# Masked multi-head graph attention and a top-two mixture-of-experts feed-forward layer

A Trainium2 kernel in raw Bass, and a series of changes to it. Each change is traced through the code, then its result is given.

The kernel normalizes 1354 rows, runs eight heads of masked attention over tiles of 128 rows, normalizes again and routes each row to two of eight GELU experts. Five engine programs run side by side and are ordered only by named semaphores with running counts. The tensor engine does transposes, and does projections, scores and expert matmuls from fp16 high and low halves; the scalar engine makes the attention's high halves and evaluates `Exp` and `Gelu`; the vector engine makes the attention's low halves and both halves of `ynsp` and `hT`, reduces rows and accumulates into `acc`. Meanwhile the Pool engine builds the mask in `bias`, splits the expert weights through `split_out` into `w_split`, and later scatters and gathers rows, while the sync engine issues most loads and stores. One large `arena` holds the attention buffers first and the expert buffers afterwards, so waits such as those on `acc_done`, `proj_done` and `piece_stored` guard its reuse.

## The inputs

The reference program's inputs, by name, type and shape:

~~~text
x: float32 [1354, 256]
adj: float32 [1354, 1354]
L0_gnn_Wq: float32 [256, 2048]
L0_gnn_Wk: float32 [256, 2048]
L0_gnn_Wv: float32 [256, 2048]
L0_gnn_Wout: float32 [2048, 256]
L0_ffn_Wg: float32 [256, 8]
L0_ffn_bg: float32 [8]
L0_ffn_W1: float32 [8, 256, 1024]
L0_ffn_b1: float32 [8, 1024]
L0_ffn_W2: float32 [8, 1024, 256]
L0_ffn_b2: float32 [8, 256]
~~~

## The kernel

This version passes the check below.

~~~python
from contextlib import ExitStack
import concourse.bass as bass
from concourse import mybir
ALU = mybir.AluOpType
ACT = mybir.ActivationFunctionType
AX = mybir.AxisListType
F32 = mybir.dt.float32
F16 = mybir.dt.float16
I32 = mybir.dt.int32
U32 = mybir.dt.uint32
P = 128
N = 1354
D = 256
H = 8
E = 8
FF = 1024
DT = D // P
FT = FF // P
T = (N + P - 1) // P
TAIL = N - (T - 1) * P
TP = T // 2
NP = T * P
BLOCKS = (2 * N + E * (P - 1)) // P
WIN = N // 8 + 2
PAD = 16
QW = PAD + NP
CH = [(0, 512), (512, 512), (1024, N - 1024)]
PG = [(0, 4), (4, 4), (8, T - 8)]
GROUPS = 15
EPS = 1e-5
S_X = 2.0 ** 8
S_W = 2.0 ** 9
S_Q = 2.0 ** 5
S_V = 2.0 ** 8
S_P = 2.0 ** 12
S_H = 2.0 ** 6
S_LOGIT = S_Q * S_Q * 16.0
S_ACC = S_P * S_V
MASKED = -1.0e6 * S_LOGIT
class Map:
    def __init__(self, arena):
        self.arena, self.at = arena, 0
    def take(self, cols, dt):
        size = 4 if dt in (F32, I32, U32) else 2
        view = self.arena[:, self.at // 2:(self.at + cols * size) // 2]
        self.at += cols * size
        return view if dt == F16 else view.bitcast(dt)
def build(nc, x, adj, Wq, Wk, Wv, Wout, Wg, bg, W1, b1, W2, b2, out, w_split, xs, ys):
    with ExitStack() as ctx:
        def sb(name, shape, dt):
            return ctx.enter_context(nc.sbuf_tensor(name, shape, dt))
        def sem(name):
            return ctx.enter_context(nc.semaphore(name))
        ARENA = 198528 // 2
        arena = sb("arena", [P, ARENA], F16)
        acc = sb("acc", [P, T, D], F32)
        ident = sb("ident", [P, P], F32)
        ident16 = sb("ident16", [P, P], F16)
        wscale = sb("wscale", [P, 1], F32)
        zero = sb("zero", [P, 1], F32)
        b1T = sb("b1T", [P, E * FT], F32)
        sums = sb("sums", [P, T], F32)
        rowmax = sb("rowmax", [P, T], F32)
        chunkmax = sb("chunkmax", [P, 3], F32)
        pool_credit = sb("pool_credit", [P, 1], F32)
        dve_credit = sb("dve_credit", [P, 2], F32)
        shift = sb("shift", [P, 1], F32)
        recip = sb("recip", [P, 1], F32)
        norm = sb("norm", [P, 1], F32)
        stats = sb("stats", [P, T, 6], F32)
        meanvar = sb("meanvar", [P, T, 2], F32)
        std = sb("std", [P, T], F32)
        rstd = sb("rstd", [P, T], F32)
        m = Map(arena)
        wqkv = [m.take(2 * DT * H * D, F16).rearrange("p (s f n) -> p s f n", s=2, f=DT) for _ in range(3)]
        wv_s, wk_s, wq_s = wqkv
        xnT = m.take(2 * DT * NP, F16).rearrange("p (s f n) -> p s f n", s=2, f=DT)
        vT = m.take(2 * DT * QW, F16).rearrange("p (s f n) -> p s f n", s=2, f=DT)
        kT = m.take(2 * DT * QW, F16).rearrange("p (s f n) -> p s f n", s=2, f=DT)
        at_q = m.at
        qT = m.take(2 * DT * QW, F16).rearrange("p (s f n) -> p s f n", s=2, f=DT)
        m2 = Map(arena)
        m2.at = at_q
        xn = m2.take(T * D, F32).rearrange("p (t d) -> p t d", d=D)
        vo = m.take(2 * T * D, F16).rearrange("p (s t d) -> p s t d", s=2, d=D)
        wo_s = m.take(2 * DT * D, F16).rearrange("p (s f n) -> p s f n", s=2, f=DT)
        wo_in = m.take(DT * D, F32).rearrange("p (f n) -> p f n", f=DT)
        bias = m.take(T * N, F32).rearrange("p (t n) -> p t n", n=N)
        logits = m.take(N, F32)
        prob = m.take(NP, F32)
        probT = m.take(2 * NP, F16).rearrange("p (s n) -> p s n", s=2)
        stage = m.take(3 * 1024, F32).rearrange("p (s n) -> p s n", s=3)
        assert m.at <= 2 * ARENA, m.at
        split_out = stage[:, 2, :].bitcast(F16).rearrange("p (s n) -> p s n", s=2)
        b1rows = logits[0:E * FT, 0:P]
        masked = stage[:, 0:2, :].rearrange("p s n -> p (s n)")[:, 0:N]
        f = Map(arena)
        we = f.take(E * 8192, F16).rearrange("p (e n) -> p e n", e=E)
        w1_s = [we[:, :, 2048 * s:2048 * (s + 1)].rearrange("p e (f n) -> p e f n", f=DT) for s in range(2)]
        w2_s = [we[:, :, 4096 + 2048 * s:4096 + 2048 * (s + 1)].rearrange("p e (f n) -> p e f n", f=FT)
                for s in range(2)]
        f_xb = f.take(2 * BLOCKS * D, F16)
        xb = f_xb.bitcast(F32).rearrange("p (j d) -> p j d", d=D)
        ynsp = we[:, E - 1, 0:T * 2 * D].rearrange("p (t s d) -> p t s d", s=2, d=D)
        yn = f.take(T * D, F32).rearrange("p (t d) -> p t d", d=D)
        b2bc = f.take(E * D, F32).rearrange("p (e d) -> p e d", d=D)
        hid = f.take(FF, F32)
        hT = f.take(2 * FF, F16).rearrange("p (s f n) -> p s f n", s=2, f=FT)
        xT = f.take(2 * D, F16).rearrange("p (s f n) -> p s f n", s=2, f=DT)
        wg_sb = f.take(DT * E, F32).rearrange("p (f e) -> p f e", f=DT)
        bgbc = f.take(E, F32)
        glog = f.take(T * E, F32).rearrange("p (t e) -> p t e", e=E)
        top8 = f.take(T * E, F32).rearrange("p (t e) -> p t e", e=E)
        idx8 = f.take(T * E, U32).rearrange("p (t e) -> p t e", e=E)
        idxf = f.take(T * E, F32).rearrange("p (t e) -> p t e", e=E)
        one1 = f.take(T * E, F32).rearrange("p (t e) -> p t e", e=E)
        one2 = f.take(T * E, F32).rearrange("p (t e) -> p t e", e=E)
        chosen = f.take((T + 1) * E, F32).rearrange("p (t e) -> p t e", e=E)
        rowok = f.take((T + 1) * E, F32).rearrange("p (t e) -> p t e", e=E)
        slot_e = f.take(T * E, F32).rearrange("p (t e) -> p t e", e=E)
        pick = f.take(T * E, F32).rearrange("p (t e) -> p t e", e=E)
        slotf = f.take(2 * T, F32).rearrange("p (k t) -> p k t", k=2)
        slot = f.take(2 * T, U32).rearrange("p (k t) -> p k t", k=2)
        gate = f.take(2 * T, F32).rearrange("p (k t) -> p k t", k=2)
        gap = f.take(T, F32)
        expgap = f.take(T, F32)
        den = f.take(T, F32)
        countsi = f.take(E, I32)
        padi = f.take(E, I32)
        padf = f.take(E, F32)
        ends = f.take(E, F32)
        base = f.take(E, F32)
        onesr = f.take(E, F32)
        iota_i = f.take(E, I32)
        iota_f = f.take(E, F32)
        jb_i = f.take(BLOCKS, I32)
        jb_f = f.take(BLOCKS, F32)
        jcmp = f.take(BLOCKS * E, F32).rearrange("p (j e) -> p j e", e=E)
        jexp = f.take(BLOCKS, F32)
        block_expert = f.take(BLOCKS, I32)
        tri = f.take(P, F32)
        ones = f.take(P, F32)
        assert f.at <= 2 * ARENA, f.at
        g = Map(arena)
        back = g.take(2 * T * D, F32).rearrange("p (k t d) -> p k t d", k=2, d=D)
        xb16 = f_xb.rearrange("p (j n) -> p j n", n=2 * D)
        ynT = xb.rearrange("p j d -> p (j d)")[:, 0:DT * NP].rearrange("p (f n) -> p f n", f=DT)
        ps = ctx.enter_context(nc.psum_tensor("ps", [P, 8, 512], F32))
        flat = ps[:, :, :].rearrange("p b n -> p (b n)")
        S_BANK, T_BANK, O_BANK = 0, 3, 6
        xt_bank = ps[:, 0, 0:D].bitcast(F16)
        X_BANK, H_BANK, Y_BANK = 0, 1, 3
        names = """consts_ready x_tail_zero x_loaded b1_loaded stats_done meanvar_done var_done std_done rstd_done
            xn_ready xT_done xT_hi xT_lo b1_done b1_ready w_loaded0 w_loaded1 w_loaded2 w_hi w_lo
            masks_made masks_scaled masks_ready pads_ready prob_zero xs_zeroed
            wo_free wo_loaded wo_hi wo_ready proj_done proj_hi proj_lo
            qk_done logits_done chunkmax_done rowmax_ready shift_ready exp_done t_done p_hi p_lo av_done recip_ready norm_ready acc_done
            stage_free piece_loaded0 piece_loaded1 piece_hi piece_scaled piece_split piece_stored
            x1_ready stats2_done meanvar2_done var2_done std2_done rstd2_done yn_ready base_ready ynT_done ynT_ready ynsp_hi ynsp_lo
            gate_in gate_done glog_ready top8_ready idx_ready idxf_ready gap_ready expgap_ready den_ready gate1_ready
            gate_ready onehot_ready chosen_sum chosen_ready rank_done countsi_ready padi_ready padf_ready ends_ready
            base_e_ready slot_e_ready pick_ready slotf_ready slot_ready jcmp_ready jexp_ready jmin_ready block_expert_ready route_consts
            b2_loaded scattered experts_ready ex_T ex_x ex_h gelu_done ex_h_hi ex_h_lo ex_o ys_ready
            ys_stored mix1 out_ready out_stored""".split()
        s = {n: sem(n) for n in names}
        expert_loaded = [sem(f"expert_loaded{e}") for e in range(E)]
        XB = [(0, 1), (1, BLOCKS)]
        xb_in = [sem(f"xb_in{k}") for k in range(len(XB))]
        gathered = [sem(f"gathered{t}") for t in range(T)]
        def head_start(h):
            return 169 * h + h // 4, PAD - (2 * h - 8 * (h // 4))
        assert N // 8 == 169 and N % 8 == 2
        PAIR = [0, 2, 4]
        def pair(k):
            b = PAIR[k % 3]
            return ps[:, b:b + 2, :].rearrange("p b (j n) -> p (b j) n", j=2)
        def group_io(k, part, c0):
            if 8 <= k < 11:
                a, n = PG[k - 8]
                return vo[:, part, a:a + n, :], pair(k)[:, 0:n, :], S_V / (S_Q * S_W)
            buf = vT if k < 4 else kT if k < 8 else qT
            q = k % 4 if k < 8 else k - 11
            rows = buf[:, part, q // 2, bass.ds(c0, 8 * WIN)].rearrange("p (t b) -> p b t", b=8)
            return rows[:, 4 * (q % 2):4 * (q % 2) + 4, :], pair(k)[:, :, 0:WIN], S_Q / (S_X * S_W)
        def col(buf, t):
            return buf[:, bass.ds(t, 1)]
        def sl(buf, t):
            return buf[:, bass.ds(t, 1), :].rearrange("p t n -> p (t n)")
        W1r = W1.rearrange("e k n -> (e k) n")
        W2r = W2.rearrange("e k n -> (e k) n")
        ADJ = [(0, 1), (1, 5), (5, T - 1), (T - 1, T)]
        adj_in = [sem(f"adj_in{k}") for k in range(len(ADJ))]
        block = ctx.enter_context(nc.Block())
        @block.sync
        def _(sp):
            sp.wait_ge(s["x_tail_zero"], 1)
            sp.dma_start(acc[:, 0:T - 1, :], x[0:(T - 1) * P, :].rearrange("(t p) d -> p t d", p=P)).then_inc(s["x_loaded"], 16)
            sp.dma_start(acc[0:TAIL, T - 1, :], x[(T - 1) * P:N, :]).then_inc(s["x_loaded"], 16)
            sp.dma_start(b1rows, b1.rearrange("e (f p) -> (e f) p", p=P)).then_inc(s["b1_loaded"], 16)
            c = 0
            for w in (Wv, Wk, Wq):
                for ft in range(DT):
                    for half in range(2):
                        if c >= 3:
                            sp.wait_ge(s["w_lo"], c - 2)
                        sp.dma_start(stage[:, c % 3, :], w[ft * P:(ft + 1) * P, half * 1024:(half + 1) * 1024]
                                     ).then_inc(s[f"w_loaded{c % 3}"], 16)
                        c += 1
            sp.wait_ge(s["prob_zero"], 1)
            for j in range(0, BLOCKS, 5):
                k = min(5, BLOCKS - j)
                sp.dma_start(xs[j * P:(j + k) * P, :].rearrange("(j p) d -> p j d", p=P),
                             prob[:, 0:k * D].bitcast(F16).rearrange("p (j d) -> p j d", d=2 * D)).then_inc(s["xs_zeroed"], 16)
            with sp.Fori(0, H) as h:
                sp.wait_ge(s["wo_free"], h + 1)
                sp.dma_start(wo_in, Wout[bass.ds(h * D, D), :].rearrange("(f p) n -> p f n", p=P)).then_inc(s["wo_loaded"], 16)
                for q in range(4):
                    sp.wait_ge(s["stage_free"], h * 4 + q + 1)
                    if q < 2:
                        src = W1r[bass.ds(h * D + q * P, P), :]
                        dst = stage[:, q % 2, :]
                    else:
                        src = W2r[bass.ds(h * FF + (q - 2) * 512, 512), :].rearrange("(f p) n -> p f n", p=P)
                        dst = stage[:, q % 2, :].rearrange("p (f n) -> p f n", n=D)
                    sp.dma_start(dst, src).then_inc(s[f"piece_loaded{q % 2}"], 16)
            sp.wait_ge(s["piece_stored"], 16 * 4 * E)
            sp.wait_ge(s["proj_done"], GROUPS * H)
            for e in range(E):
                if e == 4:
                    sp.wait_ge(s["acc_done"], T * H + 1)
                    sp.dma_start(wg_sb, Wg.rearrange("(f p) e -> p f e", p=P)).then_inc(s["gate_in"], 16)
                    sp.dma_start(bgbc, bg.partition_broadcast(P)).then_inc(s["gate_in"], 16)
                    sp.dma_start(b2bc, b2.partition_broadcast(P)).then_inc(s["b2_loaded"], 16)
                if e == E - 1:
                    sp.wait_ge(s["scattered"], 16 * 2 * T)
                sp.dma_start(we[:, e, :].rearrange("p (k n) -> p k n", k=4), w_split[e * P:(e + 1) * P, :, :]).then_inc(expert_loaded[e], 16)
            for e in range(E):
                sp.wait_ge(expert_loaded[e], 16)
                sp.sem_inc(s["experts_ready"], 1)
            with sp.Fori(0, BLOCKS) as j:
                sp.wait_ge(s["ys_ready"], j + 1)
                sp.dma_start(ys[bass.ds(j * P, P), :], xb[:, bass.ds(j, 1), :].rearrange("p j d -> p (j d)")).then_inc(s["ys_stored"], 16)
            with sp.Fori(0, T - 1) as t:
                sp.wait_ge(s["out_ready"], t + 1)
                sp.dma_start(out[bass.ds(t * P, P), :], acc[:, bass.ds(t, 1), :].rearrange("p t d -> p (t d)")).then_inc(s["out_stored"], 16)
            sp.wait_ge(s["out_ready"], T)
            sp.dma_start(out[(T - 1) * P:N, :], acc[0:TAIL, T - 1, :]).then_inc(s["out_stored"], 16)
            sp.wait_ge(s["out_stored"], 16 * T)
        @block.gpsimd
        def _(pool):
            gp = nc.gpsimd
            gp.memset(ident[:], 0.0).then_inc(s["consts_ready"], 1)
            pool.wait_ge(s["consts_ready"], 1)
            gp.affine_select(out=ident[:], in_=ident[:], compare_op=ALU.not_equal, fill=1.0, base=0,
                             pattern=[[-1, P]], channel_multiplier=1).then_inc(s["consts_ready"], 1)
            pool.wait_ge(s["consts_ready"], 2)
            gp.tensor_scalar(ident16[:], ident[:], 1.0, None, ALU.mult).then_inc(s["consts_ready"], 1)
            gp.memset(wscale[:], S_W).then_inc(s["consts_ready"], 1)
            gp.memset(zero[:], 0.0).then_inc(s["consts_ready"], 1)
            gp.memset(prob, 0.0).then_inc(s["prob_zero"], 1)
            gp.memset(bias[:, T - 1, :], 0.0).then_inc(s["masks_made"], 1)
            for k, (a, b) in enumerate(ADJ):
                if k < len(ADJ) - 1:
                    gp.dma_start(bias[:, a:b, :], adj[a * P:b * P, :].rearrange("(t p) n -> p t n", p=P)).then_inc(adj_in[k], 16)
                else:
                    pool.wait_ge(s["masks_made"], 1)
                    gp.dma_start(bias[0:TAIL, a, :], adj[a * P:N, :]).then_inc(adj_in[k], 16)
            pool.wait_ge(s["w_lo"], 12)
            for k, (a, b) in enumerate(ADJ):
                pool.wait_ge(adj_in[k], 16)
                for t in range(a, b):
                    row = bias[:, t, :]
                    gp.tensor_scalar(masked, row, 0.0, MASKED, ALU.is_equal, ALU.mult).then_inc(s["masks_made"], 1)
                    pool.wait_ge(s["masks_made"], t + 2)
                    gp.tensor_scalar(row, row, 2.0 * S_LOGIT, None, ALU.mult).then_inc(s["masks_scaled"], 1)
                    pool.wait_ge(s["masks_scaled"], t + 1)
                    gp.tensor_tensor(row, row, masked, ALU.add).then_inc(s["masks_ready"], 1)
                    pool.wait_ge(s["masks_ready"], t + 1)
            pool.wait_ge(s["consts_ready"], 5)
            gp.memset(pool_credit[:], 0.0).then_inc(s["stage_free"], 2)
            with pool.Fori(0, E) as e:
                for q in range(4):
                    n = e * 4 + q
                    src = stage[:, q % 2, :]
                    pool.wait_ge(s[f"piece_loaded{q % 2}"], 32 * e + 16 * (q // 2) + 16)
                    gp.tensor_tensor(src, src, wscale[:].to_broadcast([P, 1024]), ALU.mult).then_inc(s["piece_scaled"], 1)
                    pool.wait_ge(s["piece_scaled"], n + 1)
                    gp.tensor_tensor(split_out[:, 0, :], src, zero[:].to_broadcast([P, 1024]), ALU.add).then_inc(s["piece_hi"], 1)
                    pool.wait_ge(s["piece_hi"], n + 1)
                    gp.tensor_tensor(split_out[:, 1, :], src, split_out[:, 0, :], ALU.subtract).then_inc(s["stage_free"], 1)
                    pool.wait_ge(s["stage_free"], n + 3)
                    a, c = 2 * (q // 2), (q % 2) * 1024
                    dst = w_split[bass.ds(e * P, P), a:a + 2, c:c + 1024]
                    gp.dma_start(dst, split_out).then_inc(s["piece_stored"], 16)
                    pool.wait_ge(s["piece_stored"], 16 * n + 16)
            pool.wait_ge(s["acc_done"], T * H + 1)
            pool.wait_ge(s["piece_stored"], 16 * 4 * E)
            gp.memset(chosen, 0.0).then_inc(s["route_consts"], 1)
            gp.memset(rowok, 1.0).then_inc(s["route_consts"], 1)
            gp.memset(tri, 1.0).then_inc(s["route_consts"], 1)
            gp.memset(ones, 1.0).then_inc(s["route_consts"], 1)
            gp.memset(onesr, 1.0).then_inc(s["route_consts"], 1)
            gp.iota(iota_i, pattern=[[1, E]], base=0, channel_multiplier=0).then_inc(s["route_consts"], 1)
            gp.iota(jb_i, pattern=[[P, BLOCKS]], base=0, channel_multiplier=0).then_inc(s["route_consts"], 1)
            pool.wait_ge(s["route_consts"], 7)
            gp.affine_select(out=rowok, in_=rowok, compare_op=ALU.is_ge, fill=0.0, base=N - 1,
                             pattern=[[-P, T + 1], [0, E]], channel_multiplier=-1).then_inc(s["route_consts"], 1)
            gp.affine_select(out=tri, in_=tri, compare_op=ALU.is_ge, fill=0.0, base=-1,
                             pattern=[[1, P]], channel_multiplier=-1).then_inc(s["route_consts"], 1)
            pool.wait_ge(s["xs_zeroed"], 16 * ((BLOCKS + 4) // 5))
            pool.wait_ge(s["slot_ready"], 1)
            pool.wait_ge(s["ynsp_lo"], 1)
            for k in range(2):
                for t in range(T):
                    rows = P if t < T - 1 else TAIL
                    gp.indirect_dma_start(xs[:, :], bass.IndirectOffsetOnAxis(ap=slot[0:rows, k, t:t + 1], axis=0),
                                          ynsp[0:rows, t, :, :].rearrange("p s d -> p (s d)"), None).then_inc(s["scattered"], 16)
            pool.wait_ge(s["scattered"], 16 * 2 * T)
            pool.wait_ge(s["ynT_done"], TP + 1)
            pool.wait_ge(s["gate_done"], 1)
            for k, (a, b) in enumerate(XB):
                gp.dma_start(xb16[:, a:b, :], xs[a * P:b * P, :].rearrange("(j p) d -> p j d", p=P)).then_inc(xb_in[k], 16)
            pool.wait_ge(s["ys_stored"], 16 * BLOCKS)
            pool.wait_ge(s["ex_o"], BLOCKS)
            for t in range(T):
                for k in range(2):
                    rows = P if t < T - 1 else TAIL
                    gp.indirect_dma_start(back[0:rows, k, t, :], None, ys[:, :],
                                          bass.IndirectOffsetOnAxis(ap=slot[0:rows, k, t:t + 1], axis=0)).then_inc(gathered[t], 16)
        @block.scalar
        def _(act):
            A = nc.scalar
            def copy(dst, src, scale):
                return A.activation(dst, src, ACT.Copy, scale=scale)
            act.wait_ge(s["var_done"], 1)
            A.activation(std[:], std[:], ACT.Sqrt).then_inc(s["std_done"], 1)
            for k in range(TP + 1):
                w = 2 * P if k < TP else P
                act.wait_ge(s["xT_done"], k + 1)
                copy(xnT[:, 0, :, 2 * P * k:2 * P * k + w], ps[:, k, 0:2 * w].rearrange("p (f n) -> p f n", f=DT), S_X
                     ).then_inc(s["xT_hi"], 1)
            for c in range(12):
                act.wait_ge(s[f"w_loaded{c % 3}"], 16 * (c // 3 + 1))
                copy(wqkv[c // 4][:, 0, (c // 2) % 2, (c % 2) * 1024:(c % 2 + 1) * 1024], stage[:, c % 3, :], S_W).then_inc(s["w_hi"], 1)
            def probs(h, t):
                i = h * T + t
                act.wait_ge(s["shift_ready"], i + 1)
                act.wait_ge(s["xs_zeroed"], 16 * ((BLOCKS + 4) // 5))
                A.activation(prob[:, 0:N], logits, ACT.Exp, bias=shift[:], scale=1.0 / S_LOGIT,
                             accum_out=col(sums, t)).then_inc(s["exp_done"], 1)
            def probs_hi(i):
                for g_, (c0, k) in enumerate(PG):
                    act.wait_ge(s["t_done"], 3 * i + g_ + 1)
                    copy(probT[:, 0, c0 * P:(c0 + k) * P], ps[:, T_BANK + g_, 0:k * P], S_P).then_inc(s["p_hi"], 1)
            with act.Fori(0, H) as h:
                _, c0 = head_start(h)
                act.wait_ge(s["wo_loaded"], 16 * h + 16)
                copy(wo_s[:, 0, :, :], wo_in, S_W).then_inc(s["wo_hi"], 1)
                for k in range(GROUPS):
                    act.wait_ge(s["proj_done"], GROUPS * h + k + 1)
                    dst, src, scale = group_io(k, 0, c0)
                    copy(dst, src, scale).then_inc(s["proj_hi"], 1)
                probs(h, 0)
                with act.Fori(0, T - 1) as t:
                    i = h * T + t
                    probs_hi(i)
                    probs(h, t + 1)
                probs_hi(h * T + T - 1)
            act.wait_ge(s["var2_done"], 1)
            A.activation(std[:], std[:], ACT.Sqrt).then_inc(s["std2_done"], 1)
            for k in range(TP + 1):
                w = 2 * P if k < TP else P
                act.wait_ge(s["ynT_done"], k + 1)
                A.activation(ynT[:, :, 2 * P * k:2 * P * k + w], ps[:, k, 0:2 * w].rearrange("p (f n) -> p f n", f=DT),
                             ACT.Copy).then_inc(s["ynT_ready"], 1)
            act.wait_ge(s["gap_ready"], 1)
            A.activation(expgap, gap, ACT.Exp).then_inc(s["expgap_ready"], 1)
            act.wait_ge(s["block_expert_ready"], 1)
            with act.Fori(0, BLOCKS) as j:
                e = A.value_load(block_expert[0:1, bass.ds(j, 1)], min_val=0, max_val=E - 1)
                for ft in range(FT):
                    if ft % 4 == 0:
                        act.wait_ge(s["ex_h"], 2 * j + ft // 4 + 1)
                        act.wait_ge(s["ex_h_lo"], 2 * j + ft // 4 + 1)
                    last = A.activation(hid[:, ft * P:(ft + 1) * P], flat[:, 512 * H_BANK + ft * P:512 * H_BANK + (ft + 1) * P],
                                        ACT.Gelu, bias=b1T[:, bass.ds(e * FT + ft, 1)], scale=1.0 / (S_X * S_W))
                    if ft % 4 == 3:
                        last.then_inc(s["gelu_done"], 1)
        @block.vector
        def _(dve):
            V = nc.vector
            def layernorm(tag, dst, eps_sem):
                with dve.Fori(0, T) as t:
                    V.bn_stats(sl(stats, t), sl(acc, t)).then_inc(s["stats%s_done" % tag], 1)
                dve.wait_ge(s["stats%s_done" % tag], T)
                for t in range(T):
                    V.bn_aggr(meanvar[:, t, :], stats[:, t, :]).then_inc(s["meanvar%s_done" % tag], 1)
                dve.wait_ge(s["meanvar%s_done" % tag], T)
                V.tensor_scalar(std[:], meanvar[:, :, 1], EPS, None, ALU.add).then_inc(s["var%s_done" % tag], 1)
                dve.wait_ge(s["std%s_done" % tag], 1)
                V.reciprocal(rstd[:], std[:]).then_inc(s["rstd%s_done" % tag], 1)
                dve.wait_ge(s["rstd%s_done" % tag], 1)
                with dve.Fori(0, T) as t:
                    mean = meanvar[:, bass.ds(t, 1), 0:1].rearrange("p t k -> p (t k)")
                    V.tensor_scalar(sl(dst, t), sl(acc, t), mean, col(rstd, t), ALU.subtract, ALU.mult).then_inc(eps_sem, 1)
            V.memset(acc[:, T - 1, :], 0.0).then_inc(s["x_tail_zero"], 1)
            dve.wait_ge(s["x_loaded"], 32)
            layernorm("", xn, s["xn_ready"])
            dve.wait_ge(s["xn_ready"], T)
            V.tensor_scalar(acc[:, :, :], acc[:, :, :], S_ACC, None, ALU.mult).then_inc(s["acc_done"], 1)
            for k in range(TP + 1):
                w = 2 * P if k < TP else P
                dve.wait_ge(s["xT_hi"], k + 1)
                V.scalar_tensor_tensor(xnT[:, 1, :, 2 * P * k:2 * P * k + w], ps[:, k, 0:2 * w].rearrange("p (f n) -> p f n", f=DT),
                                       S_X, xnT[:, 0, :, 2 * P * k:2 * P * k + w], ALU.mult, ALU.subtract).then_inc(s["xT_lo"], 1)
            dve.wait_ge(s["b1_done"], 1)
            V.tensor_copy(b1T[:], ps[:, 6, 0:E * FT]).then_inc(s["b1_ready"], 1)
            V.memset(qT[:, :, :, PAD + N - 8:QW], 0.0).then_inc(s["pads_ready"], 1)
            V.memset(vT[:, :, :, PAD + N - 8:QW], 0.0).then_inc(s["pads_ready"], 1)
            for c in range(12):
                w = wqkv[c // 4][:, :, (c // 2) % 2, (c % 2) * 1024:(c % 2 + 1) * 1024]
                dve.wait_ge(s["w_hi"], c + 1)
                last = V.scalar_tensor_tensor(w[:, 1, :], stage[:, c % 3, :], S_W, w[:, 0, :], ALU.mult, ALU.subtract)
                last.then_inc(s["w_lo"], 1)
            V.memset(dve_credit[:, 0:1], 0.0).then_inc(s["wo_free"], 1)
            def row_logits(h, t, c):
                i = h * T + t
                c0, w = CH[c]
                dve.wait_ge(s["qk_done"], 3 * i + c + 1)
                if c == 0:
                    dve.wait_ge(s["masks_ready"], t + 1)
                V.tensor_tensor(logits[:, c0:c0 + w], ps[:, S_BANK + c, 0:w],
                                bias[:, bass.ds(t, 1), c0:c0 + w].rearrange("p t n -> p (t n)"), ALU.add).then_inc(s["logits_done"], 1)
            def row_max(h, t, c):
                c0, w = CH[c]
                dve.wait_ge(s["logits_done"], 3 * (h * T + t) + c + 1)
                V.tensor_reduce(chunkmax[:, c:c + 1], logits[:, c0:c0 + w], AX.X, ALU.max).then_inc(s["chunkmax_done"], 1)
            def row_shift(h, t):
                i = h * T + t
                dve.wait_ge(s["chunkmax_done"], 3 * i + 3)
                V.tensor_reduce(col(rowmax, t), chunkmax[:, 0:3], AX.X, ALU.max).then_inc(s["rowmax_ready"], 1)
                dve.wait_ge(s["rowmax_ready"], i + 1)
                V.tensor_scalar(shift[:], col(rowmax, t), -1.0 / S_LOGIT, None, ALU.mult).then_inc(s["shift_ready"], 1)
            def probs_lo(i, g_):
                c0, k = PG[g_]
                dve.wait_ge(s["p_hi"], 3 * i + g_ + 1)
                V.scalar_tensor_tensor(probT[:, 1, c0 * P:(c0 + k) * P], ps[:, T_BANK + g_, 0:k * P], S_P,
                                       probT[:, 0, c0 * P:(c0 + k) * P], ALU.mult, ALU.subtract).then_inc(s["p_lo"], 1)
            def gather_rows(h, t):
                i = h * T + t
                V.reciprocal(recip[:], col(sums, t)).then_inc(s["recip_ready"], 1)
                dve.wait_ge(s["recip_ready"], i + 1)
                V.scalar_tensor_tensor(norm[:], col(rowmax, t), 0.5 * MASKED, recip[:], ALU.is_gt, ALU.mult).then_inc(s["norm_ready"], 1)
                dve.wait_ge(s["norm_ready"], i + 1)
                dve.wait_ge(s["av_done"], i + 1)
                V.scalar_tensor_tensor(sl(acc, t), ps[:, O_BANK, 0:D], norm[:], sl(acc, t), ALU.mult, ALU.add).then_inc(s["acc_done"], 1)
            with dve.Fori(0, H) as h:
                _, c0 = head_start(h)
                dve.wait_ge(s["wo_hi"], h + 1)
                V.scalar_tensor_tensor(wo_s[:, 1, :, :], wo_in, S_W, wo_s[:, 0, :, :], ALU.mult, ALU.subtract).then_inc(s["wo_free"], 1)
                for k in range(GROUPS):
                    dve.wait_ge(s["proj_hi"], GROUPS * h + k + 1)
                    hi, src, scale = group_io(k, 0, c0)
                    lo, _, _ = group_io(k, 1, c0)
                    V.scalar_tensor_tensor(lo, src, scale, hi, ALU.mult, ALU.subtract).then_inc(s["proj_lo"], 1)
                for c in range(3):
                    row_logits(h, 0, c)
                    row_max(h, 0, c)
                row_shift(h, 0)
                with dve.Fori(0, T - 1) as t:
                    i = h * T + t
                    dve.wait_ge(s["exp_done"], i + 1)
                    row_logits(h, t + 1, 0)
                    row_logits(h, t + 1, 1)
                    row_max(h, t + 1, 0)
                    row_max(h, t + 1, 1)
                    for g_ in range(3):
                        probs_lo(i, g_)
                    row_logits(h, t + 1, 2)
                    row_max(h, t + 1, 2)
                    row_shift(h, t + 1)
                    gather_rows(h, t)
                for g_ in range(3):
                    probs_lo(h * T + T - 1, g_)
                gather_rows(h, T - 1)
            dve.wait_ge(s["acc_done"], T * H + 1)
            V.tensor_scalar(acc[:, :, :], acc[:, :, :], 1.0 / S_ACC, None, ALU.mult).then_inc(s["x1_ready"], 1)
            dve.wait_ge(s["x1_ready"], 1)
            layernorm("2", yn, s["yn_ready"])
            dve.wait_ge(s["yn_ready"], T)
            V.tensor_tensor(acc[:, :, :], acc[:, :, :], yn, ALU.add).then_inc(s["base_ready"], 1)
            V.tensor_scalar(ynsp[:, :, 0, :], yn, S_X, None, ALU.mult).then_inc(s["ynsp_hi"], 1)
            dve.wait_ge(s["ynsp_hi"], 1)
            V.scalar_tensor_tensor(ynsp[:, :, 1, :], yn, S_X, ynsp[:, :, 0, :], ALU.mult, ALU.subtract).then_inc(s["ynsp_lo"], 1)
            dve.wait_ge(s["gate_in"], 32)
            dve.wait_ge(s["gate_done"], 1)
            V.tensor_tensor(glog, ps[:, 6, 0:T * E].rearrange("p (t e) -> p t e", e=E),
                            bgbc.unsqueeze(1).to_broadcast([P, T, E]), ALU.add).then_inc(s["glog_ready"], 1)
            dve.wait_ge(s["glog_ready"], 1)
            for t in range(T):
                V.max(top8[:, t, :], glog[:, t, :]).then_inc(s["top8_ready"], 1)
            dve.wait_ge(s["top8_ready"], T)
            V.tensor_tensor(gap, top8[:, :, 1], top8[:, :, 0], ALU.subtract).then_inc(s["gap_ready"], 1)
            for t in range(T):
                V.max_index(idx8[:, t, :], top8[:, t, :], glog[:, t, :]).then_inc(s["idx_ready"], 1)
            dve.wait_ge(s["idx_ready"], T)
            V.tensor_copy(idxf, idx8).then_inc(s["idxf_ready"], 1)
            dve.wait_ge(s["route_consts"], 9)
            V.tensor_copy(iota_f, iota_i).then_inc(s["idxf_ready"], 1)
            V.tensor_copy(jb_f, jb_i).then_inc(s["idxf_ready"], 1)
            dve.wait_ge(s["idxf_ready"], 3)
            for k, one in enumerate((one1, one2)):
                V.tensor_tensor(one, iota_f.unsqueeze(1).to_broadcast([P, T, E]), idxf[:, :, k:k + 1].to_broadcast([P, T, E]),
                                ALU.is_equal).then_inc(s["onehot_ready"], 1)
            dve.wait_ge(s["onehot_ready"], 2)
            V.tensor_tensor(chosen[:, 0:T, :], one1, one2, ALU.add).then_inc(s["chosen_sum"], 1)
            dve.wait_ge(s["chosen_sum"], 1)
            V.tensor_tensor(chosen, chosen, rowok, ALU.mult).then_inc(s["chosen_ready"], 1)
            dve.wait_ge(s["expgap_ready"], 1)
            V.tensor_scalar(den, expgap, 1.0, None, ALU.add).then_inc(s["den_ready"], 1)
            dve.wait_ge(s["den_ready"], 1)
            V.reciprocal(gate[:, 0, :], den).then_inc(s["gate1_ready"], 1)
            dve.wait_ge(s["gate1_ready"], 1)
            V.tensor_tensor(gate[:, 1, :], expgap, gate[:, 0, :], ALU.mult).then_inc(s["gate_ready"], 1)
            rank = ps[:, 7, 0:(T + 1) * E].rearrange("p (t e) -> p t e", e=E)
            dve.wait_ge(s["rank_done"], 1)
            V.tensor_scalar(countsi, rank[:, T, :], float(P - 1), None, ALU.add).then_inc(s["countsi_ready"], 1)
            dve.wait_ge(s["countsi_ready"], 1)
            V.tensor_scalar(padi, countsi, -P, None, ALU.bitwise_and).then_inc(s["padi_ready"], 1)
            dve.wait_ge(s["padi_ready"], 1)
            V.tensor_copy(padf, padi).then_inc(s["padf_ready"], 1)
            dve.wait_ge(s["padf_ready"], 1)
            V.tensor_tensor_scan(ends, onesr, padf, 0.0, ALU.mult, ALU.add).then_inc(s["ends_ready"], 1)
            dve.wait_ge(s["ends_ready"], 1)
            V.tensor_tensor(base, ends, padf, ALU.subtract).then_inc(s["base_e_ready"], 1)
            dve.wait_ge(s["base_e_ready"], 1)
            V.tensor_tensor(slot_e, rank[:, 0:T, :], base.unsqueeze(1).to_broadcast([P, T, E]), ALU.add).then_inc(s["slot_e_ready"], 1)
            dve.wait_ge(s["slot_e_ready"], 1)
            for k, one in enumerate((one1, one2)):
                V.tensor_tensor(pick, one, slot_e, ALU.mult).then_inc(s["pick_ready"], 1)
                dve.wait_ge(s["pick_ready"], k + 1)
                V.tensor_reduce(slotf[:, k, :], pick, AX.X, ALU.add).then_inc(s["slotf_ready"], 1)
                dve.wait_ge(s["slotf_ready"], k + 1)
            V.tensor_copy(slot, slotf).then_inc(s["slot_ready"], 1)
            V.tensor_tensor(jcmp[0:1, :, :], jb_f[0:1, :].unsqueeze(2).to_broadcast([1, BLOCKS, E]),
                            ends[0:1, :].unsqueeze(1).to_broadcast([1, BLOCKS, E]), ALU.is_ge).then_inc(s["jcmp_ready"], 1)
            dve.wait_ge(s["jcmp_ready"], 1)
            V.tensor_reduce(jexp[0:1, :], jcmp[0:1, :, :], AX.X, ALU.add).then_inc(s["jexp_ready"], 1)
            dve.wait_ge(s["jexp_ready"], 1)
            V.tensor_scalar(block_expert[0:1, :], jexp[0:1, :], float(E - 1), None, ALU.min).then_inc(s["block_expert_ready"], 1)
            dve.wait_ge(s["block_expert_ready"], 1)
            def x_parts(j):
                dve.wait_ge(s["ex_T"], j + 1)
                V.tensor_copy(xT.rearrange("p s f n -> p (s f n)"), xt_bank).then_inc(s["ex_x"], 1)
            def h_parts(j):
                for half in range(2):
                    src = hid[:, 512 * half:512 * (half + 1)]
                    hi, lo = (hT[:, k, 4 * half:4 * half + 4, :].rearrange("p f n -> p (f n)") for k in range(2))
                    dve.wait_ge(s["gelu_done"], 2 * j + half + 1)
                    V.tensor_scalar(hi, src, S_H, None, ALU.mult).then_inc(s["ex_h_hi"], 1)
                    dve.wait_ge(s["ex_h_hi"], 2 * j + half + 1)
                    V.scalar_tensor_tensor(lo, src, S_H, hi, ALU.mult, ALU.subtract).then_inc(s["ex_h_lo"], 1)
            def y_rows(j):
                e = V.value_load(block_expert[0:1, bass.ds(j, 1)], min_val=0, max_val=E - 1)
                dve.wait_ge(s["ex_o"], j + 1)
                V.scalar_tensor_tensor(sl(xb, j), ps[:, Y_BANK, 0:D], 1.0 / (S_H * S_W), sl(b2bc, e),
                                       ALU.mult, ALU.add).then_inc(s["ys_ready"], 1)
            V.memset(dve_credit[:, 1:2], 0.0).then_inc(s["ex_h_lo"], 2)
            dve.wait_ge(s["b2_loaded"], 16)
            x_parts(0)
            x_parts(1)
            h_parts(0)
            with dve.Fori(1, BLOCKS - 1) as j:
                x_parts(j + 1)
                y_rows(j - 1)
                h_parts(j)
            y_rows(BLOCKS - 2)
            h_parts(BLOCKS - 1)
            y_rows(BLOCKS - 1)
            for t in range(T):
                rows = P if t < T - 1 else TAIL
                dve.wait_ge(gathered[t], 32)
                V.scalar_tensor_tensor(acc[0:rows, t, :], back[0:rows, 0, t, :], gate[0:rows, 0, t:t + 1], acc[0:rows, t, :],
                                       ALU.mult, ALU.add).then_inc(s["mix1"], 1)
                dve.wait_ge(s["mix1"], t + 1)
                V.scalar_tensor_tensor(acc[0:rows, t, :], back[0:rows, 1, t, :], gate[0:rows, 1, t:t + 1], acc[0:rows, t, :],
                                       ALU.mult, ALU.add).then_inc(s["out_ready"], 1)
        @block.tensor
        def _(pe):
            M = nc.tensor
            def three(dst, lhs, rhs, start, stop):
                for n, (a, b) in enumerate(((0, 0), (1, 0), (0, 1))):
                    last = M.matmul(dst, lhs(a), rhs(b), start=start and n == 0, stop=stop and n == 2)
                return last
            def transposed(src, ready, done):
                for k in range(TP + 1):
                    tiles = 2 if k < TP else 1
                    for j in range(tiles):
                        pe.wait_ge(ready, 2 * k + j + 1)
                        for ft in range(DT):
                            last = M.transpose(ps[:, k, (ft * tiles + j) * P:(ft * tiles + j + 1) * P],
                                               src[:, 2 * k + j, ft * P:(ft + 1) * P], ident[:])
                    last.then_inc(done, 1)
            pe.wait_ge(s["consts_ready"], 3)
            transposed(xn, s["xn_ready"], s["xT_done"])
            pe.wait_ge(s["b1_loaded"], 16)
            M.transpose(ps[:, 6, 0:E * FT], b1rows, ident[0:E * FT, 0:E * FT]).then_inc(s["b1_done"], 1)
            def project(h, k, w, dst_dt, half, t0):
                if k >= 3:
                    pe.wait_ge(s["proj_lo"], GROUPS * h + k - 2)
                dst = pair(k)
                for j in range(4):
                    b = 4 * half + j
                    for ft in range(DT):
                        last = three(dst[:, j, 0:WIN], lambda a: w[:, a, ft, b * D + dst_dt * P:b * D + (dst_dt + 1) * P],
                                     lambda c: xnT[:, c, ft, bass.ds(t0, WIN)], ft == 0, ft == DT - 1)
                last.then_inc(s["proj_done"], 1)
            def project_out(h, k):
                pe.wait_ge(s["proj_lo"], GROUPS * h + k - 2)
                dst = pair(k)
                c0, n = PG[k - 8]
                for j in range(n):
                    at = PAD + (c0 + j) * P
                    for ft in range(DT):
                        last = three(dst[:, j, 0:D], lambda a: vT[:, a, ft, at:at + P], lambda c: wo_s[:, c, ft, :],
                                     ft == 0, ft == DT - 1)
                last.then_inc(s["proj_done"], 1)
            def scores(h, t, c, first=False):
                c0, w = CH[c]
                if not first:
                    pe.wait_ge(s["logits_done"], 3 * (h * T + t) + c - 2)
                at = t * P + PAD
                for ft in range(DT):
                    last = three(ps[:, S_BANK + c, 0:w], lambda a: qT[:, a, ft, bass.ds(at, P)] if not first else qT[:, a, ft, PAD:PAD + P],
                                 lambda b: kT[:, b, ft, PAD + c0:PAD + c0 + w], ft == 0, ft == DT - 1)
                last.then_inc(s["qk_done"], 1)
            def transposes(h, t, g_):
                i = h * T + t
                if g_ == 0:
                    pe.wait_ge(s["exp_done"], i + 1)
                c0, n = PG[g_]
                for j in range(n):
                    last = M.transpose(ps[:, T_BANK + g_, j * P:(j + 1) * P], prob[:, (c0 + j) * P:(c0 + j + 1) * P], ident[:])
                last.then_inc(s["t_done"], 1)
            def attend(h, t):
                i = h * T + t
                pe.wait_ge(s["acc_done"], i + 1)
                for g_, (c0, n) in enumerate(PG):
                    pe.wait_ge(s["p_lo"], 3 * i + g_ + 1)
                    for c in range(c0, c0 + n):
                        k = P if c < T - 1 else TAIL
                        last = three(ps[:, O_BANK, 0:D], lambda a: probT[0:k, a, c * P:(c + 1) * P],
                                     lambda b: vo[0:k, b, c, :], c == 0, c == T - 1)
                last.then_inc(s["av_done"], 1)
            pe.wait_ge(s["xT_lo"], TP + 1)
            pe.wait_ge(s["b1_ready"], 1)
            pe.wait_ge(s["pads_ready"], 2)
            with pe.Fori(0, H) as h:
                t0, _ = head_start(h)
                for n, w in ((0, wv_s), (4, wk_s)):
                    pe.wait_ge(s["w_lo"], n + 4)
                    for k in range(4):
                        project(h, n + k, w, k // 2, k % 2, t0)
                pe.wait_ge(s["wo_free"], h + 2)
                for k in range(8, 11):
                    project_out(h, k)
                pe.wait_ge(s["w_lo"], 12)
                for k in range(4):
                    project(h, 11 + k, wq_s, k // 2, k % 2, t0)
                pe.wait_ge(s["proj_lo"], GROUPS * h + GROUPS)
                for c in range(3):
                    scores(h, 0, c, first=True)
                with pe.Fori(0, T - 1) as t:
                    scores(h, t + 1, 0)
                    scores(h, t + 1, 1)
                    for g_ in range(3):
                        transposes(h, t, g_)
                    scores(h, t + 1, 2)
                    attend(h, t)
                for g_ in range(3):
                    transposes(h, T - 1, g_)
                attend(h, T - 1)
            pe.wait_ge(s["acc_done"], T * H + 1)
            transposed(yn, s["yn_ready"], s["ynT_done"])
            pe.wait_ge(s["gate_in"], 32)
            pe.wait_ge(s["ynT_ready"], TP + 1)
            for t in range(T):
                for ft in range(DT):
                    last = M.matmul(ps[:, 6, t * E:(t + 1) * E], ynT[:, ft, t * P:(t + 1) * P], wg_sb[:, ft, :],
                                    start=ft == 0, stop=ft == DT - 1)
            last.then_inc(s["gate_done"], 1)
            pe.wait_ge(s["route_consts"], 9)
            pe.wait_ge(s["chosen_ready"], 1)
            rank = ps[:, 7, 0:(T + 1) * E].rearrange("p (t e) -> p t e", e=E)
            M.matmul(rank, ones, chosen[:, T:T + 1, :].to_broadcast([P, T + 1, E]), start=True, stop=False)
            for t in range(T):
                M.matmul(rank[:, t + 1:T + 1, :], ones, chosen[:, t:t + 1, :].to_broadcast([P, T - t, E]),
                         start=False, stop=False, skip_group_check=True)
            last = M.matmul(rank, tri, chosen, start=False, stop=True)
            last.then_inc(s["rank_done"], 1)
            def block_T(j):
                if not isinstance(j, int) or j > 0:
                    pe.wait_ge(s["ex_x"], j)
                for q in range(2 * DT):
                    last = M.transpose(xt_bank[:, q * P:(q + 1) * P],
                                       xb16[:, bass.ds(j, 1), q * P:(q + 1) * P].rearrange("p j n -> p (j n)"), ident16[:])
                last.then_inc(s["ex_T"], 1)
            def block_H(j, e):
                pe.wait_ge(s["experts_ready"], e + 1)
                pe.wait_ge(s["ex_x"], j + 1)
                for half in range(2):
                    if not isinstance(j, int) or j > 0:
                        pe.wait_ge(s["gelu_done"], 2 * j - 1 + half)
                    for ft in range(4 * half, 4 * half + 4):
                        for k in range(DT):
                            last = three(flat[:, 512 * H_BANK + ft * P:512 * H_BANK + (ft + 1) * P],
                                         lambda a: w1_s[a][:, bass.ds(e, 1), k, ft * P:(ft + 1) * P].rearrange("p e n -> p (e n)"),
                                         lambda b: xT[:, b, k, :], k == 0, k == DT - 1)
                    last.then_inc(s["ex_h"], 1)
            def block_O(j, e):
                if not isinstance(j, int) or j > 0:
                    pe.wait_ge(s["ys_ready"], j)
                for ft in range(FT):
                    if ft % 4 == 0:
                        pe.wait_ge(s["ex_h_lo"], 2 * j + ft // 4 + 3)
                    last = three(ps[:, Y_BANK, 0:D], lambda a: hT[:, a, ft, :],
                                 lambda b: w2_s[b][:, bass.ds(e, 1), ft, :].rearrange("p e n -> p (e n)"), ft == 0, ft == FT - 1)
                last.then_inc(s["ex_o"], 1)
            def expert(j):
                return M.value_load(block_expert[0:1, bass.ds(j, 1)], min_val=0, max_val=E - 1)
            pe.wait_ge(s["block_expert_ready"], 1)
            pe.wait_ge(xb_in[0], 16)
            block_T(0)
            block_H(0, expert(0))
            for q in xb_in[1:]:
                pe.wait_ge(q, 16)
            block_T(1)
            with pe.Fori(1, BLOCKS - 1) as j:
                block_H(j, expert(j))
                block_T(j + 1)
                block_O(j - 1, expert(j - 1))
            block_H(BLOCKS - 1, expert(BLOCKS - 1))
            block_O(BLOCKS - 2, expert(BLOCKS - 2))
            block_O(BLOCKS - 1, expert(BLOCKS - 1))
_INS = ["x", "adj", "L0_gnn_Wq", "L0_gnn_Wk", "L0_gnn_Wv", "L0_gnn_Wout", "L0_ffn_Wg", "L0_ffn_bg",
        "L0_ffn_W1", "L0_ffn_b1", "L0_ffn_W2", "L0_ffn_b2"]
def kernel(**inputs):
    import numpy as _np
    import concourse.bacc as _bacc
    from concourse import mybir as _mybir
    from concourse.bass_utils import run_bass_kernel_spmd as _run
    nc = _bacc.Bacc("TRN2", target_bir_lowering=False, num_devices=1)
    arrays, args = {}, []
    for name in _INS:
        a = _np.ascontiguousarray(inputs[name])
        arrays[f"in_{name}_dram"] = a
        args.append(nc.dram_tensor(f"in_{name}_dram", a.shape, _mybir.dt.from_np(a.dtype), kind="ExternalInput").ap())
    args.append(nc.dram_tensor("out_0_dram", (N, D), F32, kind="ExternalOutput").ap())
    args.append(nc.dram_tensor("w_split_dram", (E * P, 4, 2048), F16, kind="Internal").ap())
    args.append(nc.dram_tensor("xs_dram", (BLOCKS * P, 2 * D), F16, kind="Internal").ap())
    args.append(nc.dram_tensor("ys_dram", (BLOCKS * P, D), F32, kind="Internal").ap())
    build(nc, *args)
    r = _run(nc, [arrays], core_ids=[0])
    return r.results[0]["out_0_dram"]
~~~

## The check

Each version is built for the chip and then run in the instruction-level simulator with its race detector on. The run must end, and the outputs must be finite and agree with the reference within bounds. A version can fail by a data race (a PSUM bank conflict among them), a semaphore race, a deadlock, NaN or inf, wrong values, a read of memory that it has not written, or a refusal by the build. The simulator fills memory that was never written with NaN and refuses most reads of bytes that still belong to an earlier tile.

## Change 1, to the kernel above

~~~diff
--- before.py
+++ after.py
@@ -422,7 +422,7 @@
                 dve.wait_ge(s["w_hi"], c + 1)
                 last = V.scalar_tensor_tensor(w[:, 1, :], stage[:, c % 3, :], S_W, w[:, 0, :], ALU.mult, ALU.subtract)
                 last.then_inc(s["w_lo"], 1)
-            V.memset(dve_credit[:, 0:1], 0.0).then_inc(s["wo_free"], 1)
+            V.memset(dve_credit[:], 0.0).then_inc(s["wo_free"], 1)
             def row_logits(h, t, c):
                 i = h * T + t
                 c0, w = CH[c]
@@ -565,7 +565,7 @@
                 dve.wait_ge(s["ex_o"], j + 1)
                 V.scalar_tensor_tensor(sl(xb, j), ps[:, Y_BANK, 0:D], 1.0 / (S_H * S_W), sl(b2bc, e),
                                        ALU.mult, ALU.add).then_inc(s["ys_ready"], 1)
-            V.memset(dve_credit[:, 1:2], 0.0).then_inc(s["ex_h_lo"], 2)
+            V.memset(dve_credit[:], 0.0).then_inc(s["ex_h_lo"], 2)
             dve.wait_ge(s["b2_loaded"], 16)
             x_parts(0)
             x_parts(1)
~~~

Both credit memsets on the vector engine now write all of `dve_credit` instead of one column each, with the same increments of `wo_free` and `ex_h_lo`. Two things are to be checked: whether the first memset's write of `dve_credit` is ordered before the second's, and whether no instruction depends on the contents of either column.

After the first memset the vector program enters the loop over heads, which opens with `dve.wait_ge(s["wo_hi"], h + 1)`. For head 0 that needs the scalar engine's copy of `wo_in`, which needs `wo_loaded` at 16. The sync engine issues that load behind `sp.wait_ge(s["wo_free"], h + 1)`, a count of 1. The memset alone can supply it, because the other increment of `wo_free` stands behind the `wo_hi` wait. The first memset has therefore completed before the vector engine passes that wait, and the second one comes after all eight heads. Their writes to the same two columns are ordered.

`dve_credit` is allocated as `[P, 2]`, so the wider writes stay inside it. Apart from the allocation it is named only as the destination of these two memsets; no instruction takes it as an input. Only the increments matter, and they stand. `wo_free` reaches 1 + 8 = 9, the largest value of `h + 2`. `ex_h_lo` reaches 2 + 2 × 29 = 60, the last count in `block_O`, 2 × 28 + 1 + 3.

Verdict: it passes the check.

Result: the version passed the check.

## Change 2, to the kernel above

~~~diff
--- before.py
+++ after.py
@@ -644,7 +644,7 @@
                 last.then_inc(s["t_done"], 1)
             def attend(h, t):
                 i = h * T + t
-                pe.wait_ge(s["acc_done"], i + 1)
+                pe.wait_ge(s["acc_done"], i)
                 for g_, (c0, n) in enumerate(PG):
                     pe.wait_ge(s["p_lo"], 3 * i + g_ + 1)
                     for c in range(c0, c0 + n):
@@ -680,7 +680,7 @@
                 for g_ in range(3):
                     transposes(h, T - 1, g_)
                 attend(h, T - 1)
-            pe.wait_ge(s["acc_done"], T * H + 1)
+            pe.wait_ge(s["acc_done"], T * H)
             transposed(yn, s["yn_ready"], s["ynT_done"])
             pe.wait_ge(s["gate_in"], 32)
             pe.wait_ge(s["ynT_ready"], TP + 1)
~~~

The tensor engine's waits on `acc_done` are lowered by one, in `attend` and ahead of the transposes of `yn`. Two things are to be checked: whether `gather_rows` of the previous row has finished reading `O_BANK` before `attend` overwrites it, and whether the last read of `O_BANK` is ordered before the gate matmuls write that bank.

`acc_done` gains 1 from the scaling of `acc` and 1 from each `gather_rows`. A count of i thus covers the scaling and rows 0 to i − 2, and leaves out row i − 1. Ahead of its first matmul `attend` also waits for `p_lo` at 3i + 1, which `probs_lo(i, 0)` supplies. The vector program places that instruction after the `gather_rows` of row i − 1, within a head and from one head to the next. The Trainium skill's page "PSUM — Partial Sum Buffer" states that the VectorE queue is strict FIFO, so the older read of `O_BANK` is over when `probs_lo(i, 0)` signals. For i = 0 the bank's reader is the copy into `b1T`, awaited through `b1_ready`.

`transposed` opens with `pe.wait_ge(ready, 2 * k + j + 1)` on `yn_ready`. The vector engine produces `yn` only behind `dve.wait_ge(s["acc_done"], T * H + 1)`, which is 89: the scaling and all 88 rows. The attention's last read of bank 6 therefore precedes the first transpose, and the gate matmuls come later still, behind `ynT_ready` at 6.

Verdict: it passes the check.

Result: the version passed the check.

## Change 3, on top of change 2

~~~diff
--- before.py
+++ after.py
@@ -61,9 +61,7 @@
         b1T = sb("b1T", [P, E * FT], F32)
         sums = sb("sums", [P, T], F32)
         rowmax = sb("rowmax", [P, T], F32)
-        chunkmax = sb("chunkmax", [P, 3], F32)
-        pool_credit = sb("pool_credit", [P, 1], F32)
-        dve_credit = sb("dve_credit", [P, 2], F32)
+        chunkmax = sb("chunkmax", [P, 4], F32)
         shift = sb("shift", [P, 1], F32)
         recip = sb("recip", [P, 1], F32)
         norm = sb("norm", [P, 1], F32)
@@ -151,7 +149,7 @@
         xt_bank = ps[:, 0, 0:D].bitcast(F16)
         X_BANK, H_BANK, Y_BANK = 0, 1, 3
         names = """consts_ready x_tail_zero x_loaded b1_loaded stats_done meanvar_done var_done std_done rstd_done
-            xn_ready xT_done xT_hi xT_lo b1_done b1_ready w_loaded0 w_loaded1 w_loaded2 w_hi w_lo
+            xn_ready xT_done xT_hi xT_lo acc_scaled b1_done b1_ready w_loaded0 w_loaded1 w_loaded2 w_hi w_lo
             masks_made masks_scaled masks_ready pads_ready prob_zero xs_zeroed
             wo_free wo_loaded wo_hi wo_ready proj_done proj_hi proj_lo
             qk_done logits_done chunkmax_done rowmax_ready shift_ready exp_done t_done p_hi p_lo av_done recip_ready norm_ready acc_done
@@ -227,7 +225,7 @@
             sp.wait_ge(s["proj_done"], GROUPS * H)
             for e in range(E):
                 if e == 4:
-                    sp.wait_ge(s["acc_done"], T * H + 1)
+                    sp.wait_ge(s["acc_done"], T * H)
                     sp.dma_start(wg_sb, Wg.rearrange("(f p) e -> p f e", p=P)).then_inc(s["gate_in"], 16)
                     sp.dma_start(bgbc, bg.partition_broadcast(P)).then_inc(s["gate_in"], 16)
                     sp.dma_start(b2bc, b2.partition_broadcast(P)).then_inc(s["b2_loaded"], 16)
@@ -277,7 +275,7 @@
                     gp.tensor_tensor(row, row, masked, ALU.add).then_inc(s["masks_ready"], 1)
                     pool.wait_ge(s["masks_ready"], t + 1)
             pool.wait_ge(s["consts_ready"], 5)
-            gp.memset(pool_credit[:], 0.0).then_inc(s["stage_free"], 2)
+            gp.memset(chunkmax[:, 3:4], 0.0).then_inc(s["stage_free"], 2)
             with pool.Fori(0, E) as e:
                 for q in range(4):
                     n = e * 4 + q
@@ -285,6 +283,7 @@
                     pool.wait_ge(s[f"piece_loaded{q % 2}"], 32 * e + 16 * (q // 2) + 16)
                     gp.tensor_tensor(src, src, wscale[:].to_broadcast([P, 1024]), ALU.mult).then_inc(s["piece_scaled"], 1)
                     pool.wait_ge(s["piece_scaled"], n + 1)
+                    pool.wait_ge(s["piece_stored"], 16 * n)
                     gp.tensor_tensor(split_out[:, 0, :], src, zero[:].to_broadcast([P, 1024]), ALU.add).then_inc(s["piece_hi"], 1)
                     pool.wait_ge(s["piece_hi"], n + 1)
                     gp.tensor_tensor(split_out[:, 1, :], src, split_out[:, 0, :], ALU.subtract).then_inc(s["stage_free"], 1)
@@ -292,8 +291,7 @@
                     a, c = 2 * (q // 2), (q % 2) * 1024
                     dst = w_split[bass.ds(e * P, P), a:a + 2, c:c + 1024]
                     gp.dma_start(dst, split_out).then_inc(s["piece_stored"], 16)
-                    pool.wait_ge(s["piece_stored"], 16 * n + 16)
-            pool.wait_ge(s["acc_done"], T * H + 1)
+            pool.wait_ge(s["acc_done"], T * H)
             pool.wait_ge(s["piece_stored"], 16 * 4 * E)
             gp.memset(chosen, 0.0).then_inc(s["route_consts"], 1)
             gp.memset(rowok, 1.0).then_inc(s["route_consts"], 1)
@@ -407,7 +405,7 @@
             dve.wait_ge(s["x_loaded"], 32)
             layernorm("", xn, s["xn_ready"])
             dve.wait_ge(s["xn_ready"], T)
-            V.tensor_scalar(acc[:, :, :], acc[:, :, :], S_ACC, None, ALU.mult).then_inc(s["acc_done"], 1)
+            V.tensor_scalar(acc[:, :, :], acc[:, :, :], S_ACC, None, ALU.mult).then_inc(s["acc_scaled"], 1)
             for k in range(TP + 1):
                 w = 2 * P if k < TP else P
                 dve.wait_ge(s["xT_hi"], k + 1)
@@ -422,7 +420,7 @@
                 dve.wait_ge(s["w_hi"], c + 1)
                 last = V.scalar_tensor_tensor(w[:, 1, :], stage[:, c % 3, :], S_W, w[:, 0, :], ALU.mult, ALU.subtract)
                 last.then_inc(s["w_lo"], 1)
-            V.memset(dve_credit[:, 0:1], 0.0).then_inc(s["wo_free"], 1)
+            V.memset(chunkmax[:, 2:3], 0.0).then_inc(s["wo_free"], 1)
             def row_logits(h, t, c):
                 i = h * T + t
                 c0, w = CH[c]
@@ -483,7 +481,8 @@
                 for g_ in range(3):
                     probs_lo(h * T + T - 1, g_)
                 gather_rows(h, T - 1)
-            dve.wait_ge(s["acc_done"], T * H + 1)
+            dve.wait_ge(s["acc_done"], T * H)
+            dve.wait_ge(s["acc_scaled"], 1)
             V.tensor_scalar(acc[:, :, :], acc[:, :, :], 1.0 / S_ACC, None, ALU.mult).then_inc(s["x1_ready"], 1)
             dve.wait_ge(s["x1_ready"], 1)
             layernorm("2", yn, s["yn_ready"])
@@ -565,7 +564,7 @@
                 dve.wait_ge(s["ex_o"], j + 1)
                 V.scalar_tensor_tensor(sl(xb, j), ps[:, Y_BANK, 0:D], 1.0 / (S_H * S_W), sl(b2bc, e),
                                        ALU.mult, ALU.add).then_inc(s["ys_ready"], 1)
-            V.memset(dve_credit[:, 1:2], 0.0).then_inc(s["ex_h_lo"], 2)
+            V.memset(chunkmax[:, 0:1], 0.0).then_inc(s["ex_h_lo"], 2)
             dve.wait_ge(s["b2_loaded"], 16)
             x_parts(0)
             x_parts(1)
~~~

The scaling of `acc` now signals `acc_scaled`, remaining `acc_done` counts drop by one, credit memsets move into `chunkmax`, and the `piece_stored` wait moves ahead of the next `split_out` write. Two things are to be checked: whether the scaling of `acc` is ordered before the first `gather_rows` reads it, and whether each store has finished reading `split_out` before it is rewritten.

Between the scaling and the head loop the vector program has 22 operations: 6 for `xT_lo`, the `b1T` copy, 2 pad memsets, 12 for `w_lo` and the `wo_free` memset. That memset leads through `wo_loaded` to the wait on `wo_hi`. The scaling stands ahead of that memset in the VectorE queue, which is strict FIFO, so it is complete when the vector engine passes the wait on `wo_hi`, and `gather_rows` sees the scaled `acc`. `acc_done` now counts rows alone, 8 × 11 = 88, which is what every `T * H` wait asks; in `attend`, i covers rows 0 to i − 1.

At piece n, n stores have been issued, and `pool.wait_ge(s["piece_stored"], 16 * n)` needs all of their increments before either write of `split_out`. The multiply ahead of it touches `stage` slot 0 or 1; `split_out` is slot 2. After the loop 512 is awaited before `chosen` is written into the arena.

Column 3 of `chunkmax` is Pool's alone, since `row_shift` reads `0:3`. Column 2 is cleared before the first `row_max`, and column 0 after `rowmax_ready` reached 88.

Verdict: it passes the check.

Result: the version passed the check.

## Change 4, to the kernel above

~~~diff
--- before.py
+++ after.py
@@ -285,6 +285,7 @@
                     pool.wait_ge(s[f"piece_loaded{q % 2}"], 32 * e + 16 * (q // 2) + 16)
                     gp.tensor_tensor(src, src, wscale[:].to_broadcast([P, 1024]), ALU.mult).then_inc(s["piece_scaled"], 1)
                     pool.wait_ge(s["piece_scaled"], n + 1)
+                    pool.wait_ge(s["piece_stored"], 16 * n + 16)
                     gp.tensor_tensor(split_out[:, 0, :], src, zero[:].to_broadcast([P, 1024]), ALU.add).then_inc(s["piece_hi"], 1)
                     pool.wait_ge(s["piece_hi"], n + 1)
                     gp.tensor_tensor(split_out[:, 1, :], src, split_out[:, 0, :], ALU.subtract).then_inc(s["stage_free"], 1)
~~~

A wait for `piece_stored` to reach `16 * n + 16` is added in the Pool weight-splitting loop, ahead of the first write to `split_out`. Two things are to be checked: whether the stores issued before this wait can bring `piece_stored` to that count, and whether the previous store has finished reading `split_out` when it is rewritten.

At n = 0 the added wait asks for `piece_stored` at 16. The first store, `gp.dma_start(dst, split_out).then_inc(s["piece_stored"], 16)`, stands further down in the same iteration of the same Pool program. No store has been issued, the count is 0, and no other engine adds to it. The Pool engine waits for its own later instruction.

For the second place, the wait at the end of the body already holds piece n until its store completes, so the previous store would be finished. The rewrite is never reached.

`stage_free` stays at its credit of 2. In its pass for head 0 the sync engine loads pieces 0 and 1, then needs `stage_free` at 3 for piece 2 and stops. Head 0 of the attention can finish, since its masks precede the Pool loop. Head 1's `wo_in` is never loaded: the scalar engine waits for `wo_loaded` at 32, so the vector engine waits for `wo_hi` at 2. `proj_lo` stays at 15, and the tensor engine stops at k = 3, which needs 16. All five engines are held.

Verdict: it deadlocks.

Result: the version deadlocked.

~~~text
DeadlockException: Deadlock detected!
simulate(): machine quiescent with 44 timeline(s) still parked — deadlock:
  core 0 I-1054: parked on SemWait { wait: SyncWait { sync_type: semaphore, id: 128, ant_name: Some("wo_hi"), wait_mode: sem_ge_reg, wait_value: None, wait_reg: Some("DVE_tmp_1051") }, receive_overhead_ns: 7 }
  core 0 I-1896: parked on DeviceAcquire { device: Engine { engine: PE, component: WAIT_STAGE }, role: OTHER, parts: DeviceParts { mask: 65535, mode: 0 } }
  core 0 I-1896: parked on SemWait { wait: SyncWait { sync_type: semaphore, id: 132, ant_name: Some("proj_lo"), wait_mode: sem_ge_reg, wait_value: None, wait_reg: Some("PE_tmp_1893") }, receive_overhead_ns: 29 }
  core 0 I-1897: parked on DeviceAcquire { device: Engine { engine: PE, component: WAIT_STAGE }, role: OTHER, parts: DeviceParts { mask: 65535, mode: 0 } }
[cut]
~~~

## Change 5, to the kernel above

~~~diff
--- before.py
+++ after.py
@@ -422,7 +422,7 @@
                 dve.wait_ge(s["w_hi"], c + 1)
                 last = V.scalar_tensor_tensor(w[:, 1, :], stage[:, c % 3, :], S_W, w[:, 0, :], ALU.mult, ALU.subtract)
                 last.then_inc(s["w_lo"], 1)
-            V.memset(dve_credit[:, 0:1], 0.0).then_inc(s["wo_free"], 1)
+            V.memset(chunkmax[:, 2:3], 0.0).then_inc(s["wo_free"], 1)
             def row_logits(h, t, c):
                 i = h * T + t
                 c0, w = CH[c]
@@ -565,7 +565,7 @@
                 dve.wait_ge(s["ex_o"], j + 1)
                 V.scalar_tensor_tensor(sl(xb, j), ps[:, Y_BANK, 0:D], 1.0 / (S_H * S_W), sl(b2bc, e),
                                        ALU.mult, ALU.add).then_inc(s["ys_ready"], 1)
-            V.memset(dve_credit[:, 1:2], 0.0).then_inc(s["ex_h_lo"], 2)
+            V.memset(chunkmax[:, 0:1], 0.0).then_inc(s["ex_h_lo"], 2)
             dve.wait_ge(s["b2_loaded"], 16)
             x_parts(0)
             x_parts(1)
~~~

The two vector-engine credit memsets now write columns 2 and 0 of `chunkmax` in place of the columns of `dve_credit`. Two things are to be checked: whether the memset of column 2 is ordered before `row_max` first writes that column, and whether the last `row_shift` has read column 0 before the second memset clears it.

The first `row_max` to write column 2 of `chunkmax` is `row_max(h, 0, 2)` inside head 0. That head opens with `dve.wait_ge(s["wo_hi"], h + 1)`. The scalar copy behind `wo_hi` needs the load of `wo_in`, and that load needs `wo_free` at 1, which only the completed memset can give. The memset of column 2 is therefore finished before `row_max` writes there. Its zero is never read either: `row_shift` waits for `chunkmax_done` at 3i + 3, so all three columns hold the row's own maxima.

The last `row_shift` is row 7 × 11 + 10 = 87. Its reduction over `chunkmax[:, 0:3]` adds the 88th `rowmax_ready`, and the vector engine waits for that 88 before computing `shift`. The read of column 0 is complete there, and `chunkmax_done` at 264 had already shown the last write of it complete. The second memset follows in the same program after the second normalization and the routing, and no later line reads `chunkmax`. The credits of 1 to `wo_free` and 2 to `ex_h_lo` are unchanged.

Verdict: it passes the check.

Result: the version passed the check.
